# A change to a kernel

A Trainium2 kernel in raw Bass. Each change is traced through the code before it is run; then its result is given, and at the end why.

## The inputs

From the reference program:

~~~python
kernel_name = 'mk_sandwich_d1_jaxref_r8_1efdc5'
~~~

The reference program's inputs, by name, type and shape:

~~~text
L0_attn_in_sequence_bwc: float32 [2, 2048, 128]
L0_attn_projection_1nck: float32 [1, 16, 128, 8]
L0_attn_halves: float32 [16, 28]
L0_attn_diagonals_nk: float32 [16, 8]
L0_attn_mixer_w: float32 [128, 128]
L0_attn_mixer_b: float32 [128]
L0_ffn_gate_w: float32 [8, 128]
L0_ffn_beta: float32 [8]
L0_ffn_gate_proj_w: float32 [8, 128, 256]
L0_ffn_up_proj_w: float32 [8, 128, 256]
L0_ffn_down_proj_w: float32 [8, 256, 128]
L0_ffn_shared_gate_w: float32 [1, 128, 256]
L0_ffn_shared_up_w: float32 [1, 128, 256]
L0_ffn_shared_down_w: float32 [1, 256, 128]
~~~

## The kernel

This version passes the check below. Parts that the changes do not touch are left out, as marked.

~~~python
from contextlib import ExitStack
import concourse.bass as bass
from concourse import mybir
F32 = mybir.dt.float32
F32R = mybir.dt.float32r
BF16 = mybir.dt.bfloat16
I32 = mybir.dt.int32
U32 = mybir.dt.uint32
ALU = mybir.AluOpType
ACT = mybir.ActivationFunctionType
AX = mybir.AxisListType
P = 128
G = 4
EPS = 1e-5
TOPK = 2
def build_sandwich(nc, x, proj, halves, diag, mixer_w, mixer_b, gate_w, beta,
                   wg, wu, wd, sg, su, sd, out):
    B, W, C = x.shape
    H, K = diag.shape
    E, _, M = wg.shape
    MC = M // P
    TPB = W // P
    QS = TPB // G
    STEPS = B * QS
    TILES = B * TPB
    T = B * W
    assert C == P and H * K == P and B == 2 and TOPK * M == 4 * P and STEPS == E
    REGION = T + P
    ROW = P + 4
    EMPTY_REGION = E * REGION
    UNROLL = 12
    SLOTS = -(-((TOPK * T + E * (P - 1)) // P) // UNROLL) * UNROLL
    NOWHERE = TOPK * T
    SRC = 4
    SENT = 16 * G * TOPK
    x_v = x.rearrange("b (p j) c -> p b j c", p=P)
    out_v = out.rearrange("b (p j) c -> p b j c", p=P)
    with ExitStack() as ctx:
        def sb(name, shape, dt=F32):
            return ctx.enter_context(nc.sbuf_tensor(name, shape, dt))
        def sem(name):
            return ctx.enter_context(nc.semaphore(name))
# ... lines 43 to 45 left out
        X = sb("X", [P, B, TPB, C])
        xnT = sb("xnT", [P, B, TPB * P])
        x1 = sb("x1", [P, B, TPB, C])
        ysh = sb("ysh", [P, B, TPB, C])
        ids = sb("ids", [P, TOPK, B, TPB], I32)
        gu_f = sb("gu_f", [P, E + 1, 2 * M])
        gu_hi = sb("gu_hi", [P, E, 2 * M], F32R)
# ... lines 53 to 58 stand in the diff
        ones_b = sb("ones_b", [P, P], BF16)
        iota8 = sb("iota8", [P, E])
        centre = sb("centre", [P, P])
        ones_row = sb("ones_row", [1, P])
        ones_r = sb("ones_r", [1, P], F32R)
# ... lines 64 to 66 left out
        upto = sb("upto", [1, E, E])
        regbase = sb("regbase", [P, E])
        mhalf = sb("mhalf", [P, 2, G])
        table_in = sb("table_in", [P, G])
        empty_row = sb("empty_row", [P, ROW])
        Wc = sb("Wc", [P, H, K])
        WT = sb("WT", [P, P])
        mix = sb("mix", [P, C])
        mixT = sb("mixT", [P, C])
        mixb = sb("mixb", [P, 1])
        ucomp = sb("ucomp", [P, K])
        dcomp = sb("dcomp", [P, 1])
# ... lines 79 to 82 left out
        LT = sb("LT", [P, P])
        gw = sb("gw", [E, C])
        gwT = sb("gwT", [P, E])
        beta_bc = sb("beta_bc", [P, E])
        S_sb = [sb(f"S_sb{b}", [P, P]) for b in range(B)]
        T1 = [sb(f"T1_{b}", [P, P]) for b in range(B)]
        Gm = [sb(f"Gm{b}", [P, P]) for b in range(B)]
        R_sb = [sb(f"R_sb{b}", [P, P]) for b in range(B)]
        A_sb = [sb(f"A_sb{b}", [P, P]) for b in range(B)]
# ... lines 92 to 95 left out
        rstd1 = sb("rstd1", [P, STEPS, G])
        shift1 = sb("shift1", [P, STEPS, G])
        sumsq = [sb(f"sumsq{u}", [P, G]) for u in range(2)]
        vpe = [sb(f"vpe_{u}", [P, 2, G]) for u in range(2)]
        rstd = [sb(f"rstd_{u}", [P, 2, G]) for u in range(2)]
        st3 = [sb(f"st3_{u}", [P, G, 6]) for u in range(2)]
        mv3 = [sb(f"mv3_{u}", [P, G, 2]) for u in range(2)]
        src = [sb(f"src{u}", [P, TOPK, G, ROW]) for u in range(SRC)]
# ... lines 104 to 111 stand in the diff
        chosen = sb("chosen", [P, G, TOPK, E])
        picked = sb("picked", [P, G, TOPK, E])
        mask = sb("mask", [P, G + 1, E], BF16)
# ... lines 115 to 118 left out
        pad_row = sb("pad_row", [1, E], I32)
        cnt = sb("cnt", [1, E])
        cnti = sb("cnti", [1, E], I32)
        ntiles_i = sb("ntiles_i", [1, E], I32)
        ntiles = sb("ntiles", [1, E])
# ... lines 124 to 131 stand in the diff
        row_g = sb("row_g", [1, SLOTS])
        row_i = sb("row_i", [1, SLOTS], I32)
        rowt = [sb(f"rowt{v}", [P, ROW]) for v in range(UNROLL)]
# ... lines 135 to 143 left out
        first_y = X
        second_y = xnT[:].rearrange("p b (t c) -> p b t c", c=C)
        bank = [ctx.enter_context(nc.psum_tensor(f"bank{i}", [P, 512], F32)) for i in range(8)]
        xnT_ps = bank[4:6]
        S_ps = [bank[6 + b][:, 0:P] for b in range(B)]
        chain_ps = [bank[6 + b][:, P:2 * P] for b in range(B)]
        LT_ps = bank[2][:, 0:P]
        gwT_ps = bank[3][:, 2 * P:2 * P + E]
        WT_ps = bank[3][:, 0:P]
# ... lines 153 to 158 stand in the diff
        lg_ps = bank[3][:, 0:G * E].rearrange("p (i e) -> p i e", i=G)
        pre_ps = bank[3][:, 128:128 + (G + 1) * E].rearrange("p (i e) -> p i e", i=G + 1)
        gate_ps = [bank[4], bank[6]]
        up_ps = [bank[5], bank[7]]
        rowT_ps = bank[0:2]
# ... lines 164 to 167 left out
        x_in = [sem(f"x_in{n}") for n in range(STEPS)]
        attn_w_in = sem("attn_w_in")
        metric_in = sem("metric_in")
        router_w_in = sem("router_w_in")
        shared_in = sem("shared_in")
        gu_in = sem("gu_in")
# ... lines 174 to 179 stand in the diff
        prep_sb = sem("prep_sb")
        bias_ready = sem("bias_ready")
        metric_ready = sem("metric_ready")
# ... lines 183 to 189 left out
        xn_done = sem("xn_done")
        gram_tr = sem("gram_tr")
        gram_done = sem("gram_done")
        xnT_done = sem("xnT_done")
        chain_mm = [sem(f"chain_mm{b}") for b in range(B)]
        chain_sb = [sem(f"chain_sb{b}") for b in range(B)]
# ... lines 196 to 202 stand in the diff
        vpe3_done = sem("vpe3_done")
        xt_done = sem("xt_done")
        xT_tr = sem("xT_tr")
# ... lines 206 to 219 left out
        hid_done = sem("hid_done")
        ysh_mm = sem("ysh_mm")
        ysh_done = sem("ysh_done")
        down_c = sem("down_c")
# ... lines 224 to 253 left out
        def after(eng, s, value):
            if not isinstance(value, int) or value > 0:
                eng.wait_ge(s, value)
# ... lines 257 to 268 left out
        def tiles(t, s):
            return t[:, s // QS, s % QS * G:(s % QS + 1) * G]
        def tile(t, s, i):
            return t[:, s // QS, s % QS * G + i, :]
        def bc(ap, axis, shape):
# ... lines 274 to 289 stand in the diff
            sp.dma_start(gu_f[:, 0:E, 0:M], wg.rearrange("e h m -> h e m")).then_inc(gu_in, 16)
            sp.dma_start(gu_f[:, 0:E, M:2 * M], wu.rearrange("e h m -> h e m")).then_inc(gu_in, 16)
            for e in range(E):
                sp.dma_start(down[:, e, :, :], wd[e].rearrange("(a p) h -> p a h", p=P)).then_inc(down_in, 16)
            sp.wait_ge(route_consts, 1)
            sp.dma_start(rows_d[EMPTY_REGION:EMPTY_REGION + P, :], empty_row[:]).then_inc(empty_out, 16)
            pad_at = [sp.alloc_register(f"pad_at{e}") for e in range(E)]
            sp.wait_ge(pad_ready, 1)
            sp.reg_load(pad_at, pad_row[0:1, 0:E])
            for e in range(E):
                row = sp.snap(pad_at[e], min_val=0, max_val=EMPTY_REGION)
                sp.dma_start(rows_d[bass.ds(row, P), :], empty_row[:]).then_inc(pads_out, 16)
            sp.wait_ge(tables, 1)
            for u in range(SRC):
                sp.wait_ge(rows_out[u], SENT * STEPS // SRC)
            sp.wait_ge(empty_out, 16)
            sp.wait_ge(pads_out, 16 * E)
# ... lines 307 to 327 left out
        def _(gp):
            done = [0]
            def link(ins):
                done[0] += 1
                ins.then_inc(pool_chain, 1)
                gp.wait_ge(pool_chain, done[0])
# ... lines 334 to 336 left out
            link(nc.gpsimd.affine_select(out=ident[:], in_=ident[:], compare_op=ALU.not_equal, fill=1.0,
                                         base=0, pattern=[[-1, P]], channel_multiplier=1))
# ... lines 339 to 341 left out
            link(nc.gpsimd.affine_select(out=headmask[:], in_=headmask[:], compare_op=ALU.is_ge, fill=0.0,
                                         base=0, pattern=[[-K, H], [0, K]], channel_multiplier=1))
            link(nc.gpsimd.affine_select(out=headmask[:], in_=headmask[:], compare_op=ALU.is_ge, fill=0.0,
                                         base=K - 1, pattern=[[K, H], [0, K]], channel_multiplier=-1))
# ... lines 346 to 357 left out
            def ln1(s):
                gp.wait_ge(mv1_done, s + 1)
                nc.gpsimd.tensor_scalar(nmean1[:, s, :], mv1[:, s, :, 0], -1.0, None, ALU.mult)
                gp.wait_ge(vpe1_done, s + 1)
                link(nc.gpsimd.tensor_tensor(rstd1[:, s, :], vpe1[:, s, :], mhalf[:, 0, :], ALU.pow))
                nc.gpsimd.tensor_tensor(shift1[:, s, :], nmean1[:, s, :], rstd1[:, s, :],
                                        ALU.mult).then_inc(ln1_done, 1)
            for s in range(QS):
                ln1(s)
            gp.wait_ge(metric_in, 16 * K)
            nc.gpsimd.tensor_tensor(ubig[:].rearrange("p (h k) -> p h k", h=H),
                                    bc(ucomp[:], 1, [P, H, K]), headmask[:], ALU.mult).then_inc(metric_ready, 1)
            link(nc.gpsimd.tensor_scalar(iddiag[:], ident[:], dcomp[:], None, ALU.mult))
            gp.wait_ge(metric_ready, 1)
            nc.gpsimd.tensor_tensor(udiag[:], ubig[:], iddiag[:], ALU.add).then_inc(metric_ready, 1)
            for s in range(QS, STEPS):
                ln1(s)
            def rest_of_constants():
                nc.gpsimd.memset(ones_b[:], 1.0)
                link(nc.gpsimd.memset(below[:], 1.0))
                link(nc.gpsimd.affine_select(out=below[:], in_=below[:], compare_op=ALU.is_gt, fill=0.0,
                                             base=0, pattern=[[1, P]], channel_multiplier=-1))
                link(nc.gpsimd.memset(upto[:], 1.0))
                link(nc.gpsimd.affine_select(out=upto[:], in_=upto[:], compare_op=ALU.is_ge, fill=0.0,
# ... lines 382 to 407 stand in the diff
            def store(j, v):
                gp.wait_ge(eo_done, j * UNROLL + v + 1)
                gp.sem_inc(waits_apart, 1)
# ... lines 411 to 415 left out
            for n, (s, at, count) in enumerate(units):
                u = n % 2
                after(gp, sum_done, n - 1)
                gp.wait_ge(sumsq4_done, n + 1)
                nc.gpsimd.tensor_scalar(vpe[u][:, 1, 0:count], sumsq[u][:, 0:count], 1.0 / P, EPS, ALU.mult,
                                        ALU.add).then_inc(ln4_c, 1)
                gp.wait_ge(ln4_c, 2 * n + 1)
                nc.gpsimd.tensor_tensor(rstd[u][:, 1, 0:count], vpe[u][:, 1, 0:count], mhalf[:, 0, 0:count],
# ... lines 424 to 452 stand in the diff
                nc.scalar.activation(S_sb[b][:], S_ps[b], ACT.Copy).then_inc(chain_sb[b], 1)
            def chain_copy(b, n, dst):
                act.wait_ge(chain_mm[b], n)
                nc.scalar.activation(dst[b][:], chain_ps[b], ACT.Copy).then_inc(chain_sb[b], 1)
            def LT_copy():
                act.wait_ge(LT_mm, 1)
                nc.scalar.activation(LT[:], LT_ps, ACT.Copy).then_inc(LT_sb, 1)
            def squares(i):
                act.wait_ge(attn_mm, i + 1)
                after(act, vpe2_done, i - 1)
                for n in range(G):
                    last = nc.scalar.activation(junk[i % 2][:, n, :], attn_ps[i][:, n * P:(n + 1) * P], ACT.Square,
                                                accum_out=sumsq[i % 2][:, n:n + 1])
                last.then_inc(sumsq_done, 1)
            def xT_copy(i):
                act.wait_ge(xT_tr, i + 1)
                after(act, gu_mm, (i - 1) * MC)
                nc.scalar.activation(xT[i % 2][:], xT_ps[:, :], ACT.Copy).then_inc(xT_sb, 1)
            def tanh(i):
                act.wait_ge(lgb_done, i + 1)
                after(act, prob_c, (i - 1) * 2)
                nc.scalar.activation(th[i % 2][:], lg_ps, ACT.Tanh, scale=0.5).then_inc(th_done, 1)
            def second_rows(i):
                act.wait_ge(xt_done, (i + 1) * G)
                nc.scalar.activation(src[i % SRC][:, 1, :, 0:P], src[i % SRC][:, 0, :, 0:P],
                                     ACT.Copy).then_inc(src_x_done, 1)
            def silu(i, a):
                act.wait_ge(gu_mm, i * MC + a + 1)
                after(act, hid_done, (i - 1) * MC + a + 1)
                nc.scalar.activation(silT[a][:], gate_ps[a][:, :], ACT.Silu).then_inc(silu_done, 1)
            def ysh_copy(i):
                act.wait_ge(ysh_mm, i + 1)
                nc.scalar.activation(tiles(ysh, i).rearrange("p i c -> p (i c)"), ysh_ps[:, :],
                                     ACT.Copy).then_inc(ysh_done, 1)
            def high(e):
                nc.scalar.activation(gu_hi[:, e, :], gu_f[:, e, :], ACT.Copy).then_inc(gu_hi_done, 1)
            def centre_down(e, n):
                for a in range(MC):
                    last = nc.scalar.activation(down_junk[:, a, :], down[:, e, a, :], ACT.Copy, scale=-1.0 / C,
                                                accum_out=down_nmean[:, e, a:a + 1])
                last.then_inc(down_c, 1)
                act.wait_ge(down_c, 2 * n + 1)
                for a in range(MC):
# ... lines 496 to 544 stand in the diff
                after(act, slot_mm, r - 3)
                nc.scalar.activation(rh[v % 4][:], rowT_ps[v % 2][:, 0:P], ACT.Copy).then_inc(rh_done, 1)
            def routed(j, v):
# ... lines 548 to 554 left out
                if not isinstance(r, int) or 1 <= r <= SLOTS:
# ... lines 556 to 558 left out
                    nc.scalar.activation(hidT[w].rearrange("p a t -> p (a t)"), hidT_ps[w],
                                         ACT.Copy).then_inc(hidT_done, 1)
# ... lines 561 to 576 left out
        def _(dve):
            def stats1(s):
                dve.wait_ge(x_in[s], 16)
                for i in range(G):
                    nc.vector.bn_stats(st1[s % 2][:, i, :], tile(X, s, i)).then_inc(st1_w, 1)
                for i in range(G):
                    dve.wait_ge(st1_w, s * G + i + 1)
                    last = nc.vector.bn_aggr(mv1[:, s, i, :], st1[s % 2][:, i, :])
                last.then_inc(mv1_done, 1)
                dve.wait_ge(mv1_done, s + 1)
                nc.vector.tensor_scalar(vpe1[:, s, :], mv1[:, s, :, 1], EPS, None, ALU.add).then_inc(vpe1_done, 1)
            def xnT_copy(s):
                dve.wait_ge(gram_tr, s + 1)
                nc.vector.tensor_copy(xnT[:, s // QS, s % QS * G * P:(s % QS + 1) * G * P],
                                      xnT_ps[s % 2][:, :]).then_inc(xnT_done, 1)
            def head_blocks(b):
# ... lines 593 to 604 stand in the diff
            nc.vector.tensor_tensor(metric[:], ubigT_ps, udiag[:], ALU.add).then_inc(metric_ready, 1)
            xnT_copy(3)
            dve.wait_ge(bias_ready, 1)
# ... lines 608 to 622 stand in the diff
                        scalar=rstd[(i - 1) % 2][:, 1, n:n + 1], in1=tile(X, i, n), op0=ALU.mult, op1=ALU.add
                    ).then_inc(x1_done, 1)
                for n in range(G):
                    dve.wait_ge(x1_done, i * G + n + 1)
                    nc.vector.bn_stats(st3[i % 2][:, n, :], tile(x1, i, n)).then_inc(st3_w, 1)
                for n in range(G):
                    dve.wait_ge(st3_w, i * G + n + 1)
# ... lines 630 to 639 stand in the diff
                                            rstd[i % 2][:, 0, n:n + 1], ALU.subtract, ALU.mult).then_inc(xt_done, 1)
            def choose(i):
                CH = 3
                def link(ins, n):
                    ins.then_inc(choose_c, 1)
                    dve.wait_ge(choose_c, i * CH + n)
                dve.wait_ge(logits_mm, i + 1)
                nc.vector.tensor_tensor(lgb[:], lg_ps, bc(beta_bc[:], 1, [P, G, E]), ALU.add).then_inc(lgb_done, 1)
# ... lines 648 to 664 left out
            def places(i):
# ... lines 666 to 673 left out
                nc.vector.tensor_tensor(picked[:], chosen[:], bc(place[:], 2, [P, G, TOPK, E]),
                                        ALU.mult).then_inc(place_c, 1)
# ... lines 676 to 678 left out
                with nc.allow_low_precision(reason="whole numbers below 2 ** 24"):
                    nc.vector.tensor_reduce(slot[u][:], picked[:], axis=AX.X, op=ALU.add).then_inc(src_done, 1)
                nc.vector.tensor_tensor(carry[:], carry[:], pre_ps[:, G, :], ALU.add).then_inc(place_c, 1)
# ... lines 682 to 689 stand in the diff
                                        ALU.subtract).then_inc(gu_lo_done, 1)
            def make_tables():
                n = [0]
                def link(ins):
                    n[0] += 1
                    ins.then_inc(tab_c, 1)
                    dve.wait_ge(tab_c, n[0])
# ... lines 697 to 710 left out
                link(nc.vector.scalar_tensor_tensor(out=row_g[:], in0=iota_t[:], scalar=float(P), in1=row_f[:],
                                                    op0=ALU.mult, op1=ALU.add))
                nc.vector.tensor_scalar(row_i[:], row_g[:], float(EMPTY_REGION), None, ALU.min).then_inc(tables, 1)
            variance2(0)
# ... lines 715 to 749 stand in the diff
                                        ALU.subtract).then_inc(rl_done, 1)
            def routed(j, v):
                r = j * UNROLL + v
                if not isinstance(r, int) or r < SLOTS:
                    dve.wait_ge(slot_silu, r + 1)
                    after(dve, hidT_tr, r - 1)
                    nc.vector.tensor_tensor(hid[v % 2], sgate[v % 2], gu_ps[v % 2][:, M:2 * M],
                                            ALU.mult).then_inc(slot_hid, 1)
                if not isinstance(r, int) or r + 2 < SLOTS:
                    row_low(*unit_at(j, v + 2))
                if not isinstance(r, int) or r >= 2:
                    w = (v - 2) % UNROLL
                    dve.wait_ge(y_mm, r - 1)
                    nc.vector.tensor_scalar(eo[w][:], y_ps[w % 2], rowt[w][:, P + 1:P + 2], None,
                                            ALU.mult).then_inc(eo_done, 1)
# ... lines 765 to 767 left out
            for n in range(UNITS + 3):
# ... lines 769 to 772 left out
                if n >= 3:
# ... lines 774 to 776 left out
                    for i in range(count):
                        last = nc.vector.scalar_tensor_tensor(
                            out=tile(first_y, s, at + i), in0=z_ps[m][:, i * P:(i + 1) * P],
                            scalar=rstd[m % 2][:, 1, i:i + 1], in1=tile(x1, s, at + i), op0=ALU.mult, op1=ALU.add)
                    last.then_inc(sum_done, 1)
# ... lines 782 to 806 stand in the diff
                pe.wait_ge(chain_sb[b], n)
                mm(chain_ps[b], left, right, start=True, stop=True).then_inc(chain_mm[b], 1)
            def metric_T():
                pe.wait_ge(metric_ready, 1)
                nc.tensor.transpose(ubigT_ps, ubig[:], ident[:]).then_inc(ubigT_mm, 1)
            def metric_W():
                pe.wait_ge(metric_ready, 3)
                pe.wait_ge(prep_sb, 1)
                mm(LT_ps, metric[:], WT[:], start=True, stop=True).then_inc(LT_mm, 1)
            def attention(i):
                b = i // QS
                if i == 0:
                    pe.wait_ge(bias_ready, 2)
                if i % QS == 0:
                    pe.wait_ge(chain_sb[b], 5)
                pe.wait_ge(xnT_done, i + 1)
                if i >= 2:
                    pe.wait_ge(x1_done, (1 if i == 2 else i) * G)
                for part in (bias_hi, bias_lo):
                    mm(attn_ps[i][:, :], ones_r[:], part[:].rearrange("a i c -> a (i c)"), start=part is bias_hi,
                       stop=False, skip_group_check=True)
                for n in range(G):
                    at = (i % QS * G + n) * P
# ... lines 830 to 852 stand in the diff
                    if n == 0:
                        after(pe, xT_sb, i)
                    last = nc.tensor.transpose(xT_ps[:, n * P:(n + 1) * P], src[i % SRC][:, 0, n, 0:P], ident[:])
# ... lines 856 to 862 left out
            def prefix(i):
                pe.wait_ge(mask_done, i + 1)
                pe.wait_ge(th_done, i + 1)
                mm(pre_ps, below[:], mask[:], start=True, stop=False)
                for n in range(G):
                    last = mm(pre_ps[:, n + 1:G + 1, :], ones_b[:], bc(mask[:, n, :], 1, [P, G - n, E]),
                              start=False, stop=n == G - 1)
                last.then_inc(prefix_mm, 1)
            def shared(i, a):
                if i == 0 and a == 0:
                    pe.wait_ge(shared_in, 48)
                    pe.wait_ge(xnT_done, STEPS)
                if i == 0 and a == 1:
                    for b in range(B):
                        pe.wait_ge(chain_sb[b], 5)
                after(pe, hid_done, (i - 1) * MC + a + 1)
# ... lines 879 to 917 stand in the diff
            pe.wait_ge(down_c, 2 * (E + 1))
            def row_T(j, v):
                pe.wait_ge(row_in[v], j * 16 + 16)
                after(pe, rl_done, j * UNROLL + v - 1)
                nc.tensor.transpose(rowT_ps[v % 2][:, 0:P], rowt[v][:, 0:P], ident[:]).then_inc(rowT_tr, 1)
# ... lines 923 to 931 left out
            def routed(j, v):
                r = j * UNROLL + v
                u = v % 2
                if not isinstance(r, int) or r < SLOTS:
                    e = expert(v)
                    hi, lo = rh[v % 4][:], rl[v % 4][:]
# ... lines 938 to 1014 left out
~~~

## The check

Each version is built for the chip and then run in the instruction-level simulator with its race detector on. The run must end, and the outputs must be finite and agree with the reference within bounds. A version can fail by a data race, a semaphore race, a deadlock, NaN or inf, wrong values, a read of memory that it has not written, or a refusal by the build. The simulator fills memory that was never written with NaN and refuses most reads of bytes that still belong to an earlier tile.

## Change 1, to the kernel above

~~~diff
--- before.py
+++ after.py
@@ -53,6 +53,7 @@
         gu_lo = sb("gu_lo", [P, E, 2 * M], F32R)
         down = sb("down", [P, E + 1, MC, C])
         down_nmean = sb("down_nmean", [P, E + 1, MC])
+        warm = sb("warm", [P, G * P], BF16)
         ident = sb("ident", [P, P])
         headmask = sb("headmask", [P, H, K])
         below = sb("below", [P, P], BF16)
@@ -104,8 +105,10 @@
         slot = [sb(f"slot{u}", [P, G, TOPK], U32) for u in range(SRC)]
         xT = [sb(f"xT{u}", [P, G * P]) for u in range(2)]
         silT = [sb(f"silT{a}", [P, G * P]) for a in range(MC)]
-        hT = [sb(f"hT{u}", [P, MC, G * P]) for u in range(2)]
-        xn = [hT[u // 2][:, u % 2, :].rearrange("p (i c) -> p i c", i=G) for u in range(4)]
+        xn_all = sb("xn_all", [P, 4, G, C])
+        xn = [xn_all[:, u] for u in range(4)]
+        hT = [[X[:, i // QS, i % QS * G:(i % QS + 1) * G, :].rearrange("p i c -> p (i c)"),
+               xnT[:, i // QS, i % QS * G * P:(i % QS + 1) * G * P]] for i in range(STEPS)]
         lgb = sb("lgb", [P, G, E])
         mx = sb("mx", [P, G, 8])
         ix = sb("ix", [P, G, 8], U32)
@@ -124,8 +127,8 @@
         ends8 = sb("ends8", [1, E, E])
         ends = sb("ends", [1, E])
         step_of = sb("step_of", [1, E])
-        past, past_s = (X[0:1, b].rearrange("p t c -> p (t c)")[:, 0:SLOTS * E].rearrange("p (s e) -> p s e", e=E)
-                        for b in range(B))
+        past, past_s = (xn_all[0:1, 2 * n:2 * n + 2].rearrange("p u i c -> p (u i c)")[:, 0:SLOTS * E]
+                        .rearrange("p (s e) -> p s e", e=E) for n in range(2))
         exp_f = sb("exp_f", [1, SLOTS])
         exp_i = sb("exp_i", [1, SLOTS], I32)
         row_f = sb("row_f", [1, SLOTS])
@@ -153,6 +156,7 @@
         mixT_ps = bank[3][:, P:2 * P]
         bias_ps = bank[1][0:1, 0:P]
         ubigT_ps = bank[0][:, 0:P]
+        warm_ps = bank[2]
         ysh_ps = bank[1]
         attn_ps = [bank[1] if i == 1 else bank[0] for i in range(STEPS)]
         xT_ps = bank[2]
@@ -174,6 +178,7 @@
         down_in = sem("down_in")
         zeroed = sem("zeroed")
         pool_chain = sem("pool_chain")
+        warm_set = sem("warm_set")
         consts = sem("consts")
         route_consts = sem("route_consts")
         prep_mm = sem("prep_mm")
@@ -196,7 +201,8 @@
         attn_mm = sem("attn_mm")
         sumsq_done = sem("sumsq_done")
         vpe2_done = sem("vpe2_done")
-        powers_done = sem("powers_done")
+        rstd3_done = sem("rstd3_done")
+        rstd2_done = sem("rstd2_done")
         x1_done = sem("x1_done")
         st3_w = sem("st3_w")
         mv3_done = sem("mv3_done")
@@ -274,16 +280,15 @@
             return ap.unsqueeze(axis).to_broadcast(shape)
         @block.sync
         def _(sp):
-            for s in range(STEPS):
+            for s in range(QS):
                 sp.dma_start(tiles(X, s), tiles(x_v, s)).then_inc(x_in[s], 16)
-            sp.wait_ge(zeroed, 1)
-            sp.dma_start(dcomp[:], diag.rearrange("h (k a) -> (h k) a", a=1),
-                         allow_slow_non_contiguous=True).then_inc(metric_in, 16)
-            off = 0
-            for k in range(K - 1):
-                sp.dma_start(ucomp[k:P:K, k + 1:K], halves[:, off:off + K - 1 - k],
-                             allow_slow_non_contiguous=True).then_inc(metric_in, 16)
-                off += K - 1 - k
+            sp.dma_start(Wc[:], proj[0].rearrange("n c k -> c n k")).then_inc(attn_w_in, 16)
+            sp.dma_start(mix[:], mixer_w).then_inc(attn_w_in, 16)
+            sp.dma_start(mixb[:], mixer_b.rearrange("(c a) -> c a", a=1), allow_slow_non_contiguous=True).then_inc(attn_w_in, 16)
+            for s in range(QS, STEPS):
+                sp.dma_start(tiles(X, s), tiles(x_v, s)).then_inc(x_in[s], 16)
+            sp.dma_start(gw[:], gate_w).then_inc(router_w_in, 16)
+            sp.dma_start(beta_bc[:], bc(beta, 0, [P, E])).then_inc(router_w_in, 16)
             sp.dma_start(gu_f[:, E, 0:M], sg[0]).then_inc(shared_in, 16)
             sp.dma_start(gu_f[:, E, M:2 * M], su[0]).then_inc(shared_in, 16)
             sp.dma_start(down[:, E, :, :], sd[0].rearrange("(a p) h -> p a h", p=P)).then_inc(shared_in, 16)
@@ -382,26 +387,31 @@
                                              base=0, pattern=[[1, E], [-1, E]], channel_multiplier=0))
                 link(nc.gpsimd.memset(empty_row[:], 0.0))
                 nc.gpsimd.memset(empty_row[:, P:P + 1].bitcast(I32), NOWHERE).then_inc(route_consts, 1)
-            def powers(i):
-                u, lo, hi = i % 2, 0 if i >= 0 else 1, 2 if i + 1 < STEPS else 1
-                after(gp, vpe3_done, i + 1)
-                if i + 1 < STEPS:
+            def powers(i, lo=0, hi=2):
+                u = i % 2
+                if lo == 0:
+                    gp.wait_ge(vpe3_done, i + 1)
+                    after(gp, xt_done, (i - 1) * G)
+                if hi == 2:
                     gp.wait_ge(vpe2_done, i + 2)
-                after(gp, xt_done, (i - 1) * G)
-                after(gp, x1_done, i * G)
-                nc.gpsimd.tensor_tensor(rstd[u][:, lo:hi, :], vpe[u][:, lo:hi, :], mhalf[:, lo:hi, :],
-                                        ALU.pow).then_inc(powers_done, 1)
+                    after(gp, x1_done, i * G)
+                ins = nc.gpsimd.tensor_tensor(rstd[u][:, lo:hi, :], vpe[u][:, lo:hi, :], mhalf[:, lo:hi, :], ALU.pow)
+                if lo == 0:
+                    ins.then_inc(rstd3_done, 1)
+                else:
+                    ins.then_inc(rstd2_done, 1)
             def scatter(i):
                 for n in range(G * TOPK):
                     nc.gpsimd.indirect_dma_start(
                         rows_d, bass.IndirectOffsetOnAxis(ap=slot[i % SRC][:, n // TOPK, n % TOPK:n % TOPK + 1], axis=0),
                         src[i % SRC][:, n % TOPK, n // TOPK, :], None).then_inc(rows_out[i % SRC], 16)
-            powers(-1)
+            powers(-1, lo=1)
             rest_of_constants()
-            powers(0)
+            powers(0, hi=1)
+            powers(0, lo=1)
             for i in range(STEPS):
                 if i + 1 < STEPS:
-                    powers(i + 1)
+                    powers(i + 1, hi=2 if i + 2 < STEPS else 1)
                 gp.wait_ge(src_x_done, i + 1)
                 gp.wait_ge(src_done, i + 1)
                 scatter(i)
@@ -424,29 +434,27 @@
                                         ALU.pow).then_inc(ln4_c, 1)
         @block.scalar
         def _(act):
-            act.dma_start(Wc[:], proj[0].rearrange("n c k -> c n k")).then_inc(attn_w_in, 16)
-            act.dma_start(mix[:], mixer_w).then_inc(attn_w_in, 16)
-            act.dma_start(mixb[:], mixer_b.rearrange("(c a) -> c a", a=1), allow_slow_non_contiguous=True).then_inc(attn_w_in, 16)
-            act.dma_start(gw[:], gate_w).then_inc(router_w_in, 16)
-            act.dma_start(beta_bc[:], bc(beta, 0, [P, E])).then_inc(router_w_in, 16)
             act.wait_ge(zeroed, 1)
             nc.scalar.activation(table_in[:], mhalf[:, 0, :], ACT.Silu)
+            act.dma_start(dcomp[:], diag.rearrange("h (k a) -> (h k) a", a=1),
+                          allow_slow_non_contiguous=True).then_inc(metric_in, 16)
+            off = 0
+            for k in range(K - 1):
+                act.dma_start(ucomp[k:P:K, k + 1:K], halves[:, off:off + K - 1 - k],
+                              allow_slow_non_contiguous=True).then_inc(metric_in, 16)
+                off += K - 1 - k
             def normalise(s, first, last):
                 if first == 0:
                     act.wait_ge(ln1_done, s + 1)
                     after(act, gram_tr, s - 3)
                 for i in range(first, last):
-                    ins = nc.scalar.activation(xn[s % 4][:, i, :], tile(X, s, i), ACT.Identity,
-                                               bias=shift1[:, s, i:i + 1], scale=rstd1[:, s, i:i + 1])
-                if last == G:
-                    ins.then_inc(xn_done, 1)
-            def weights():
-                act.wait_ge(prep_mm, 1)
-                nc.scalar.activation(WT[:], WT_ps, ACT.Copy)
-                nc.scalar.activation(mixT[:], mixT_ps, ACT.Copy)
-                nc.scalar.activation(gwT[:], gwT_ps, ACT.Copy).then_inc(prep_sb, 1)
+                    nc.scalar.activation(xn[s % 4][:, i, :], tile(X, s, i), ACT.Identity, bias=shift1[:, s, i:i + 1],
+                                         scale=rstd1[:, s, i:i + 1]).then_inc(xn_done, 1)
+            def weight_copy(n, dst, of):
+                act.wait_ge(prep_mm, n)
+                nc.scalar.activation(dst[:], of, ACT.Copy).then_inc(prep_sb, 1)
             def bias_copy():
-                nc.scalar.activation(ones_r[:], ones_row[:], ACT.Copy)
+                act.wait_ge(prep_mm, 3)
                 nc.scalar.activation(bias_hi[:], bc(bias_ps, 1, [1, G, C]), ACT.Copy).then_inc(bias_ready, 1)
             def gram_copy(b):
                 act.wait_ge(gram_done, b + 1)
@@ -496,49 +504,58 @@
                     last = nc.scalar.activation(down[:, e, a, :], down[:, e, a, :], ACT.Identity,
                                                 bias=down_nmean[:, e, a:a + 1])
                 last.then_inc(down_c, 1)
+            act.wait_ge(consts, 1)
+            nc.scalar.activation(ones_r[:], ones_row[:], ACT.Copy)
             for s in range(QS):
                 normalise(s, 0, G)
-            weights()
+            weight_copy(1, WT, WT_ps)
             gram_copy(0)
+            weight_copy(2, mixT, mixT_ps)
+            chain_copy(0, 1, T1)
             bias_copy()
-            chain_copy(0, 1, T1)
             LT_copy()
-            normalise(4, 0, 1)
             chain_copy(0, 3, R_sb)
+            weight_copy(4, gwT, gwT_ps)
             chain_copy(0, 4, A_sb)
-            normalise(4, 1, G)
+            normalise(4, 0, G)
             squares(0)
             squares(1)
             normalise(5, 0, G)
+            xT_copy(0)
+            second_rows(0)
+            squares(2)
+            tanh(0)
             normalise(6, 0, G)
-            for i in range(STEPS + 1):
-                if i < STEPS:
-                    xT_copy(i)
-                    second_rows(i)
-                    if i == 0:
-                        normalise(7, 0, G)
-                    tanh(i)
-                    if i == 0:
-                        squares(2)
-                        gram_copy(1)
-                        chain_copy(1, 1, T1)
-                    silu(i, 0)
-                    if i == 0:
-                        chain_copy(1, 3, R_sb)
-                        chain_copy(1, 4, A_sb)
-                    elif i + 2 < STEPS:
-                        squares(i + 2)
-                    silu(i, 1)
-                if i > 0:
-                    ysh_copy(i - 1)
-                if i == 0:
-                    act.wait_ge(shared_in, 48)
-                    centre_down(E, 0)
-                    act.wait_ge(gu_in, 32)
-                    act.wait_ge(down_in, 16 * E)
-                if i < STEPS:
-                    high(i)
-                    centre_down(i, i + 1)
+            normalise(7, 0, G)
+            act.wait_ge(shared_in, 48)
+            centre_down(E, 0)
+            gram_copy(1)
+            act.wait_ge(gu_in, 32)
+            act.wait_ge(down_in, 16 * E)
+            high(0)
+            centre_down(0, 1)
+            for i in range(1, STEPS):
+                xT_copy(i)
+                second_rows(i)
+                tanh(i)
+                if i + 2 < STEPS:
+                    squares(i + 2)
+                if i == 1:
+                    chain_copy(1, 1, T1)
+                    chain_copy(1, 3, R_sb)
+                    chain_copy(1, 4, A_sb)
+                else:
+                    silu(i - 2, 0)
+                    silu(i - 2, 1)
+                if i >= 3:
+                    ysh_copy(i - 3)
+                high(i)
+                centre_down(i, i + 1)
+            for i in range(STEPS - 2, STEPS):
+                for a in range(MC):
+                    silu(i, a)
+                ysh_copy(i - 1)
+            ysh_copy(STEPS - 1)
             def row_high(j, v):
                 r = j * UNROLL + v
                 act.wait_ge(rowT_tr, r + 1)
@@ -593,12 +610,12 @@
                 dve.wait_ge(chain_mm[b], 2)
                 nc.vector.tensor_tensor(Gm[b][:], chain_ps[b], headmask[:].rearrange("p h k -> p (h k)"),
                                         ALU.mult).then_inc(chain_sb[b], 1)
+            nc.vector.memset(warm[:], 0.0).then_inc(warm_set, 1)
             for n in range(QS):
                 stats1(n)
             xnT_copy(0)
             stats1(4)
             xnT_copy(1)
-            stats1(5)
             xnT_copy(2)
             dve.wait_ge(metric_ready, 2)
             dve.wait_ge(ubigT_mm, 1)
@@ -608,15 +625,22 @@
             nc.vector.tensor_tensor(bias_lo[:], bc(bias_ps, 1, [1, G, C]), bias_hi[:].bitcast(F32),
                                     ALU.subtract).then_inc(bias_ready, 1)
             head_blocks(0)
+            stats1(5)
             stats1(6)
             stats1(7)
+            def second_power(i):
+                if i < 2:
+                    dve.wait_ge(rstd2_done, i + 1)
+                else:
+                    dve.wait_ge(rstd3_done, i)
             def variance2(i):
                 dve.wait_ge(sumsq_done, i + 1)
-                after(dve, powers_done, i - 1)
+                if i >= 2:
+                    second_power(i - 2)
                 nc.vector.tensor_scalar(vpe[(i - 1) % 2][:, 1, :], sumsq[i % 2][:], 1.0 / P, EPS, ALU.mult,
                                         ALU.add).then_inc(vpe2_done, 1)
             def residual(i):
-                dve.wait_ge(powers_done, i + 1)
+                second_power(i)
                 for n in range(G):
                     nc.vector.scalar_tensor_tensor(
                         out=tile(x1, i, n), in0=attn_ps[i][:, n * P:(n + 1) * P],
@@ -630,10 +654,10 @@
                     last = nc.vector.bn_aggr(mv3[i % 2][:, n, :], st3[i % 2][:, n, :])
                 last.then_inc(mv3_done, 1)
                 dve.wait_ge(mv3_done, i + 1)
-                after(dve, powers_done, i)
+                after(dve, rstd3_done, i - 1)
                 nc.vector.tensor_scalar(vpe[i % 2][:, 0, :], mv3[i % 2][:, :, 1], EPS, None, ALU.add).then_inc(vpe3_done, 1)
             def normalise(i):
-                dve.wait_ge(powers_done, i + 2)
+                dve.wait_ge(rstd3_done, i + 1)
                 after(dve, rows_out[i % SRC], i // SRC * SENT)
                 for n in range(G):
                     nc.vector.tensor_scalar(src[i % SRC][:, 0, n, 0:P], tile(x1, i, n), mv3[i % 2][:, n, 0:1],
@@ -682,8 +706,7 @@
                 dve.wait_ge(place_c, i * 3 + 3)
             def hidden(i, a):
                 dve.wait_ge(silu_done, i * MC + a + 1)
-                after(dve, ysh_mm, i - 1)
-                nc.vector.tensor_tensor(hT[i % 2][:, a, :], silT[a][:], up_ps[a][:, :], ALU.mult).then_inc(hid_done, 1)
+                nc.vector.tensor_tensor(hT[i][a], silT[a][:], up_ps[a][:, :], ALU.mult).then_inc(hid_done, 1)
             def low(e):
                 dve.wait_ge(gu_hi_done, e + 1)
                 nc.vector.tensor_tensor(gu_lo[:, e, :], gu_f[:, e, :], gu_hi[:, e, :].bitcast(F32),
@@ -715,35 +738,39 @@
             residual(0)
             variance2(1)
             xnT_copy(4)
+            normalise(0)
+            residual(1)
+            variance2(2)
+            dve.wait_ge(router_w_in, 32)
+            dve.wait_ge(route_consts, 1)
+            choose(0)
             xnT_copy(5)
-            for i in range(STEPS + 1):
-                if i < STEPS:
-                    normalise(i)
+            places(0)
+            for i in range(1, STEPS):
+                normalise(i)
                 if i + 1 < STEPS:
                     residual(i + 1)
-                if i == 0:
+                if i == 1:
                     xnT_copy(6)
-                    dve.wait_ge(router_w_in, 32)
-                    dve.wait_ge(route_consts, 1)
+                choose(i)
+                if i == 1:
+                    xnT_copy(7)
+                else:
+                    hidden(i - 2, 0)
+                places(i)
+                if i + 2 < STEPS:
+                    variance2(i + 2)
                 if i == 1:
                     head_blocks(1)
-                if i < STEPS:
-                    choose(i)
-                if i == 0:
-                    xnT_copy(7)
-                if i > 0 and i < STEPS:
-                    hidden(i - 1, 0)
-                if i < STEPS:
-                    places(i)
-                if i + 2 < STEPS:
-                    variance2(i + 2)
+                else:
+                    hidden(i - 2, 1)
                 if i == STEPS - 1:
                     make_tables()
-                if i > 0:
-                    if i == STEPS:
-                        hidden(i - 1, 0)
-                    hidden(i - 1, 1)
-                    low(i - 1)
+                low(i - 1)
+            for i in range(STEPS - 2, STEPS):
+                for a in range(MC):
+                    hidden(i, a)
+            low(STEPS - 1)
             def row_low(j, v):
                 dve.wait_ge(rh_done, j * UNROLL + v + 1)
                 nc.vector.tensor_tensor(rl[v % 4][:], rowT_ps[v % 2][:, 0:P], rh[v % 4][:].bitcast(F32),
@@ -782,25 +809,28 @@
         @block.tensor
         def _(pe):
             mm = nc.tensor.matmul
-            pe.wait_ge(consts, 1)
             Wf = Wc[:].rearrange("p h k -> p (h k)")
+            def warm_up(n):
+                for _ in range(n):
+                    mm(warm_ps[:, :], warm[:, 0:P], warm[:], start=True, stop=True)
             def weights():
                 pe.wait_ge(attn_w_in, 48)
+                nc.tensor.transpose(WT_ps, Wf, ident[:]).then_inc(prep_mm, 1)
+                mm(mixT_ps, mix[:], centre[:], start=True, stop=True).then_inc(prep_mm, 1)
+                mm(bias_ps, mixb[:], centre[:], start=True, stop=True).then_inc(prep_mm, 1)
+            def router_weights():
                 pe.wait_ge(router_w_in, 32)
-                nc.tensor.transpose(WT_ps, Wf, ident[:])
-                mm(mixT_ps, mix[:], centre[:], start=True, stop=True)
-                mm(bias_ps, mixb[:], centre[:], start=True, stop=True)
                 nc.tensor.transpose(gwT_ps, gw[:], ident[0:E, 0:E]).then_inc(prep_mm, 1)
             def gram(s):
                 b = s // QS
-                pe.wait_ge(xn_done, s + 1)
                 for i in range(G):
+                    pe.wait_ge(xn_done, s * G + i + 1)
                     last = mm(S_ps[b], xn[s % 4][:, i, :], xn[s % 4][:, i, :], start=s % QS == 0 and i == 0,
                               stop=i == G - 1, skip_group_check=True)
-                if s % QS == QS - 1:
-                    last.then_inc(gram_done, 1)
-                after(pe, xnT_done, s - 1)
-                for i in range(G):
+                    if s % QS == QS - 1 and i == G - 1:
+                        last.then_inc(gram_done, 1)
+                    if i == 0:
+                        after(pe, xnT_done, s - 1)
                     last = nc.tensor.transpose(xnT_ps[s % 2][:, i * P:(i + 1) * P], xn[s % 4][:, i, :], ident[:])
                 last.then_inc(gram_tr, 1)
             def link(b, n, left, right):
@@ -830,23 +860,27 @@
                     last = mm(attn_ps[i][:, n * P:(n + 1) * P], xnT[:, b, at:at + P], A_sb[b][:], start=False, stop=True,
                               skip_group_check=True)
                 last.then_inc(attn_mm, 1)
+            pe.wait_ge(warm_set, 1)
+            warm_up(18)
+            pe.wait_ge(consts, 1)
             gram(0)
             gram(1)
+            gram(2)
             weights()
-            gram(2)
+            gram(3)
             metric_T()
-            gram(3)
             link(0, 1, S_sb[0][:], Wf)
+            link(0, 2, Wf, T1[0][:])
             metric_W()
-            link(0, 2, Wf, T1[0][:])
+            router_weights()
+            pe.wait_ge(prep_sb, 2)
             link(0, 3, Gm[0][:], mixT[:])
             pe.wait_ge(LT_sb, 1)
             link(0, 4, LT[:], R_sb[0][:])
             attention(0)
+            attention(1)
             gram(4)
-            attention(1)
-            gram(5)
-            gram(6)
+            attention(2)
             def rows_T(i):
                 for n in range(G):
                     pe.wait_ge(xt_done, i * G + n + 1)
@@ -879,39 +913,48 @@
                 for part, at in ((gate_ps[a], a * P), (up_ps[a], M + a * P)):
                     last = mm(part[:, :], gu_f[:, E, at:at + P], xT[i % 2][:], start=True, stop=True)
                 last.then_inc(gu_mm, 1)
-            def shared_down(i):
-                if i == 0:
-                    pe.wait_ge(down_c, 2)
-                    pe.wait_ge(x1_done, 2 * G)
-                pe.wait_ge(hid_done, (i + 1) * MC)
-                after(pe, ysh_done, i)
-                for n in range(G):
+            def shared_down(i, first, last):
+                if first == 0:
+                    if i == 0:
+                        pe.wait_ge(down_c, 2)
+                        pe.wait_ge(x1_done, 2 * G)
+                    pe.wait_ge(hid_done, (i + 1) * MC)
+                    after(pe, ysh_done, i)
+                for n in range(first, last):
                     for a in range(MC):
-                        last = mm(ysh_ps[:, n * P:(n + 1) * P], hT[i % 2][:, a, n * P:(n + 1) * P],
-                                  down[:, E, a, :], start=a == 0, stop=a == MC - 1)
-                last.then_inc(ysh_mm, 1)
+                        ins = mm(ysh_ps[:, n * P:(n + 1) * P], hT[i][a][:, n * P:(n + 1) * P],
+                                 down[:, E, a, :], start=a == 0, stop=a == MC - 1)
+                if last == G:
+                    ins.then_inc(ysh_mm, 1)
             rows_T(0)
             logits(0)
-            gram(7)
-            attention(2)
+            gram(5)
             pe.wait_ge(route_consts, 1)
             prefix(0)
-            link(1, 1, S_sb[1][:], Wf)
-            shared(0, 0)
-            link(1, 2, Wf, T1[1][:])
-            link(1, 3, Gm[1][:], mixT[:])
-            link(1, 4, LT[:], R_sb[1][:])
-            shared(0, 1)
+            gram(6)
+            gram(7)
             for i in range(1, STEPS):
                 rows_T(i)
+                if i >= 3:
+                    shared_down(i - 3, 0, G // 2)
                 logits(i)
-                shared(i, 0)
-                prefix(i)
                 if i + 2 < STEPS:
                     attention(i + 2)
-                shared(i, 1)
-                shared_down(i - 1)
-            shared_down(STEPS - 1)
+                prefix(i)
+                if i >= 3:
+                    shared_down(i - 3, G // 2, G)
+                if i == 1:
+                    link(1, 1, S_sb[1][:], Wf)
+                    link(1, 2, Wf, T1[1][:])
+                    link(1, 3, Gm[1][:], mixT[:])
+                    link(1, 4, LT[:], R_sb[1][:])
+                shared(i - 1, 0)
+                shared(i - 1, 1)
+            shared_down(STEPS - 3, 0, G)
+            shared(STEPS - 1, 0)
+            shared(STEPS - 1, 1)
+            shared_down(STEPS - 2, 0, G)
+            shared_down(STEPS - 1, 0, G)
             pe.wait_ge(ysh_done, STEPS)
             pe.wait_ge(tables, 1)
             pe.wait_ge(gu_lo_done, E)
~~~

### Trace

1. Hunks in order.
- `warm` (SBUF, bf16 [128,512]) and `xn_all` are new; `hT[i]` now aliases `tiles(X,i)` (a=0) and block i of `xnT` (a=1); `past`, `past_s` move into `xn_all`.
- `warm_ps = bank[2]`; semaphores `warm_set`, `rstd3_done`, `rstd2_done` replace `powers_done`.
- SP takes the weight DMAs, ACT takes `dcomp`/`ucomp`.
- `powers` gets `lo`, `hi`; `powers(0)` is split in two.
- ACT: `xn_done` per tile, `weight_copy`, `ones_r` moved, new order.
- DVE: `memset(warm)`, `second_power`, `hidden` loses `after(dve, ysh_mm, i - 1)`, new order.
- PE: `warm_up(18)`, `prep_mm` counts 1 to 4, `router_weights`, `gram` interleaved, `shared_down` in halves, new order.

2. Sizes. `P + 4` rows, `TOPK * M == 4 * P` gives M = 256, MC = 2. `for s in range(QS)` followed by `normalise(4..7)` gives QS = 4, STEPS = 8. `xn_all` is 4·4·128·4 = 8 KiB, replacing two `hT` of 4 KiB each; `warm` adds 1 KiB. SLOTS = ceil((8192+1016)//128 = 71, 12) = 72, so SLOTS·E = 576 fits the 1024 columns of each `xn_all` half.

3. Bank 3, the `weights()` writes against the `WT` read. `WT_ps = bank[3][:, 0:P]`, `mixT_ps = bank[3][:, P:2P]`. PE: transpose into `WT_ps` (prep_mm=1), then `mm(mixT_ps, ...)` (prep_mm=2) with no wait between. ACT: `weight_copy(1, WT, WT_ps)` waits `prep_mm >= 1`. Can the ACT read overlap the `mixT_ps` matmul in the same bank? ACT runs `normalise(3, 0, G)` just before; those activations increment `xn_done`, they do not wait on PE beyond `after(act, gram_tr, s - 3)`, which is 0 for s = 3 and skipped. ACT has observed only `prep_mm >= 1`. The `mixT_ps` matmul is instruction two of that group, so nothing orders it before the `WT` copy, nor the copy before it. Both cover 128 partitions of bank 3. The Trainium skill, page "PSUM — Partial Sum Buffer", states that a TensorE write and a ScalarE read on one bank and quadrant collide even on disjoint columns. Before the change a single `prep_mm` increment on the last of four instructions closed this. Now the pair is unordered on every schedule.

4. Bank 3, `router_weights()`. It writes `gwT_ps = bank[3][:, 2P:2P+E]`. Readers before it: `WT` copy (prep_sb=1) and `mixT` copy (prep_sb=2). PE waits before it: `link(0, 2, ...)` waits `chain_sb[0] >= 2`, set by `chain_copy(0, 1, T1)`, which on ACT follows `weight_copy(2, mixT, mixT_ps)`. The wait is on a later ACT instruction, and the ScalarE queue is strict FIFO, so this pair is ordered as far as in-order completion on ACT holds; the explicit `pe.wait_ge(prep_sb, 2)` comes only after. A weak point, second to step 3.

5. `gwT` copy against later bank 3 use. `weight_copy(4, gwT, gwT_ps)` gives prep_sb=3; `link(0,4)` result feeds `chain_copy(0, 4, A_sb)` after it, and `attention(0)` waits `chain_sb[0] >= 5`. The body of `logits` is left out, so whether it waits on `prep_sb` cannot be checked.

6. Bank 2. `warm_up` writes bank 2 after `warm_set`; `warm` is written by the memset first. Next user is `metric_W` on PE (`LT_ps`), same engine, `start=True`. `LT_copy` precedes `rows_T(0)` through `pe.wait_ge(LT_sb, 1)`. Output 512 fp32 fills exactly one bank; bf16 operands are legal.

7. Bank 0 and 1. `metric_T` writes `ubigT_ps` (bank 0); DVE reads it after `ubigT_mm`, and `metric_W` waits `metric_ready >= 3` ahead of `attention(0)`. `bias_ps` in bank 1: `bias_copy` waits `prep_mm >= 3`; `attention(0)` waits `bias_ready >= 2`, and `attention(1)` follows it. `attention(2)` waits `x1_done >= G` (residual(0) read of bank 0); `squares(0)` is behind it via `vpe2_done` → `rstd2_done`. Ordered.

8. `ones_r`. Written after `act.wait_ge(consts, 1)` with no increment; PE reaches it after `bias_ready`, from a later ACT instruction, the same form of chain as step 4.

9. `rstd` counts. Pool: powers(-1,lo=1) → rstd2=1; powers(0,hi=1) → rstd3=1; powers(0,lo=1) → rstd2=2, writes `rstd[0][:,1]`; powers(i≥1) → rstd3=i+1, both halves up to i=6, hi=1 at i=7. `residual(i)` reads `rstd[(i-1)%2][:,1]`: i=0 rstd2≥1, i=1 rstd2≥2, i=2 rstd3≥2 (powers(1)), i=7 rstd3≥7 (powers(6)). `normalise(7)` waits rstd3≥8, the total. Matching.

10. Progress of powers(1): needs `vpe3_done >= 2` (residual(1)) and `vpe2_done >= 3` (variance2(2)). DVE issues both before `normalise(1)`. variance2(2) needs squares(2), which needs attention(2), issued before `rows_T(0)`; ACT order `xT_copy(0)`, `second_rows(0)`, `squares(2)` needs `rows_T(0)`, reachable after `normalise(0)`. `gram(4)` needs `normalise(4)`, which needs ln1(4) from stats1(4), early. `xnT_copy(4)` follows. No cycle at this stage.

11. Middle trips. PE i=1: `attention(3)` waits `xnT_done >= 4` and `x1_done >= 3G`; DVE residual(2) comes at i=1 before `choose(1)`, satisfied. variance2(3) at DVE i=1 follows `places(1)`; PE issues attention(3) before prefix(1). `link(1,3)` needs `head_blocks(1)` after variance2(3), needing `squares(3)`, which ACT issues before `chain_copy(1, 1)`. PE `shared(i-1, a)` waits `hid_done >= (i-2)·2+a+1`, hidden(i-2,a) in DVE trip i, needing silu(i-2,a) in ACT trip i after `tanh(i)`, `squares(i+2)`; those need only logits(i) and attention(i+2), issued earlier. `xT_copy(i)` waits `gu_mm >= (i-1)·2`, shared(i-2) done in PE trip i-1. No hang found.

12. Bank 4 to 7 handover. `shared(0,0)` waits `xnT_done >= 8`, `shared(0,1)` waits both `chain_sb >= 5`. gram(6) waits `xnT_done >= 5`, gram(7) `>= 6`, issued by DVE in time.

13. `hT` aliases. hidden(i,0) overwrites `tiles(X,i)`: readers stats1, residual(i) (DVE, completed through `x1_done` waits) and ACT normalise(i), upstream of gram and xnT_copy(i). hidden(i,1) overwrites the `xnT` block read by attention(i), upstream of residual(i). Each step has its own buffer, so the dropped `ysh_mm` wait is not needed. `first_y`/`second_y` reuse X and xnT later; those writes are in left-out lines. `past` in `xn_all`: last reader gram(7), upstream of `xnT_copy(7)` on DVE before `make_tables`.

14. Weighing. Counts and ordering show no deadlock and no wrong value. Step 3 shows an ACT read of bank 3 with no semaphore path to the PE write of `mixT_ps` in the same bank... but ACT order must be rechecked: `weight_copy(1)` comes before `gram_copy(0)`, whose `gram_done` wait would have covered it, so the gap stands. It is unordered on every schedule and is met early, ahead of step 4's weaker case. The byte ranges are disjoint, so the failure depends on the bank conflict being flagged; the forecast is a data race on bank 3.

Verdict before the run: it fails with a data race (chance of passing: 30 in 100).

### Result

The version failed with a data race.

~~~text
PsumBankConflict: PSUM bank conflict (core 0): Activation READ(bank3) and the earlier PE WRITE(bank3) both use PSUM bank 3, partitions 0-31, and nothing orders them: the earlier instruction is PE instruction #44 and engine Activation is only synchronized with PE instructions through #43.
Prior Instruction I-2855 :  PE Matmult out=[dt.float32@bank3_set+128:[[512, 128], [1, 128]]] in=[dt.float32@centre_set:[[128, 128], [1, 128]], dt.float32@mix_set:[[128, 128], [1, 128]]] start_tensor_calc=True stop_tensor_calc=True tile_size=(128, 128) tile_position=(0, 0)  update:S[prep_mm]++1
Current Instruction I-1012 : ACT Activation wait:S[prep_mm]>=1 out=[dt.float32@WT_set:[[128, 128], [1, 128]]] in=[dt.float32@bank3_set:[[512, 128], [1, 128]], 0, 1, 0] func=ActivationFunctionType.Copy  update:S[prep_sb]++1
~~~

## Trying a fix

Step 3 found it: PE #44 is the `mixT_ps` matmul, while `weight_copy(1, WT, WT_ps)` waits `prep_mm` >= 1 and so knows PE only through #43, the `WT_ps` transpose. The `WT` copy must wait for count 2. The later `gwT_ps` write already follows both copies through `chain_sb[0]` >= 2.

~~~diff
--- before.py
+++ after.py
@@ -509,5 +509,5 @@
             for s in range(QS):
                 normalise(s, 0, G)
-            weight_copy(1, WT, WT_ps)
+            weight_copy(2, WT, WT_ps)
             gram_copy(0)
             weight_copy(2, mixT, mixT_ps)
~~~

With count 2 the `WT` read follows both bank 3 writes, and the `bias_ps` matmul after them uses bank 1. PE issues both counted instructions without waiting for `prep_sb`, so no cycle arises, and `prep_sb` keeps its three counts. The remaining risk is a second fault in the reordered middle trips or behind left-out waits of `logits`; the printed counts for `rstd3_done`, `ysh_mm` and the aliases agree, so a pass is more likely. Chance of passing: 80 in 100.

The patched version passed the check.

The pass confirms that count 2 cures the fault; the patched version was not run on a chip. The patch gives up the overlap of the `WT` copy with the `mixT_ps` matmul, and with it the separate use of count 1 in `prep_mm`; the other counts of the split stay in use. The patch leaves `pe.wait_ge(prep_sb, 2)` after `router_weights()`, so no second place had to be mended.

## Why change 1 failed

The rule is that of the Trainium skill, page "PSUM — Partial Sum Buffer": a bank and quadrant, not an address, is what two engines must not share unordered. Before the change, one `prep_mm` increment on the last of the four writes of `weights()` held back every copy until all were complete.

A chip is exposed too (not run): if the two accesses overlap in time, that page gives status 1004 and mostly wrong data for the reader, here `WT`.

The trace in hindsight. Step 3 decided it, naming the pair that the message reports. The result settles step 14's doubt: disjoint columns of bank 3 are flagged.

Step 4's weak point is no fault. `link(0, 2)` waits `chain_sb[0]` >= 2, which the `T1` copy raises after both bank 3 copies on ACT, and the patched version passes with `pe.wait_ge(prep_sb, 2)` still behind `router_weights()`.

Step 11 is false in "those need only logits(i) and attention(i+2)": `tanh(i)` waits `lgb_done >= i + 1` and `prob_c`, and `squares(i + 2)` also waits `vpe2_done >= i + 1`.

Step 1 is false in listing `warm_set` among the semaphores that replace `powers_done`: only `rstd3_done` and `rstd2_done` replace it, and `warm_set` is new for the `warm` memset.

Step 5 rested partly on left-out lines (`logits`), and step 13 left the later reuse of `X` and `xnT` unchecked. Step 13 is false in part in "those writes are in left-out lines": one write to `first_y` is printed, `out=tile(first_y, s, at + i)` on DVE, while no write to `second_y` is printed.

To carry over. When one semaphore increment at the end of a group of PE writes is split into one per instruction, list the PSUM bank of each output and check that a reader released early shares no bank and quadrant with a later write of the group unless another wait orders the two, as `chain_sb[0]` >= 2 does for `gwT_ps`; disjoint columns do not separate them.
